# A change to a kernel

A Trainium2 kernel in raw Bass. Each change is traced through the code before it is run; then its result is given, and at the end why.

## The inputs

From the reference program:

~~~python
kernel_name = 'mk_gps_d1_gnn_r8_e12f5e'
~~~

The reference program's inputs, by name, type and shape:

~~~text
x: float32 [1250, 512]
src: int32 [41250]
dst: int32 [41250]
L0_gnn_W_self: float32 [512, 512]
L0_gnn_W_neigh: float32 [512, 512]
L0_gnn_b: float32 [512]
L0_mix_W_qkv: float32 [1536, 512]
L0_mix_b_qkv: float32 [1536]
L0_mix_W_out: float32 [512, 512]
L0_mix_b_out: float32 [512]
L0_ffn_router_w1: float32 [128, 512]
L0_ffn_router_b1: float32 [128]
L0_ffn_router_w2: float32 [8, 128]
L0_ffn_router_b2: float32 [8]
L0_ffn_norm_s_w: float32 [512]
L0_ffn_norm_s_b: float32 [512]
L0_ffn_norm_t_w: float32 [512]
L0_ffn_norm_t_b: float32 [512]
L0_ffn_sp_in_w: float32 [4, 1536, 512]
L0_ffn_sp_in_b: float32 [4, 1536]
L0_ffn_sp_out_w: float32 [4, 512, 512]
L0_ffn_sp_out_b: float32 [4, 512]
L0_ffn_tq_w: float32 [4, 512, 512]
L0_ffn_tq_b: float32 [4, 512]
L0_ffn_tk_w: float32 [4, 512, 512]
L0_ffn_tk_b: float32 [4, 512]
L0_ffn_tv_w: float32 [4, 512, 512]
L0_ffn_tv_b: float32 [4, 512]
L0_ffn_tp_w: float32 [4, 512, 512]
L0_ffn_tp_b: float32 [4, 512]
L0_ffn_cross_in_w: float32 [1536, 512]
L0_ffn_cross_in_b: float32 [1536]
L0_ffn_cross_out_w: float32 [512, 512]
L0_ffn_cross_out_b: float32 [512]
L0_ffn_norm_mlp_w: float32 [512]
L0_ffn_norm_mlp_b: float32 [512]
L0_ffn_mlp_w1: float32 [2048, 512]
L0_ffn_mlp_b1: float32 [2048]
L0_ffn_mlp_w2: float32 [512, 2048]
L0_ffn_mlp_b2: float32 [512]
~~~

## The kernel

This version passes the check below. Parts that the changes do not touch are left out, as marked.

~~~python
import numpy as np
from contextlib import ExitStack
import concourse.bass as bass
from concourse import mybir
F32 = mybir.dt.float32
F32R = mybir.dt.float32r
F16 = mybir.dt.float16
BF16 = mybir.dt.bfloat16
I32 = mybir.dt.int32
ACT = mybir.ActivationFunctionType
ALU = mybir.AluOpType
AX = mybir.AxisListType
NODES, D, HEADS, EXPERTS = 1250, 512, 8, 4
HD = D // HEADS
SCALE = HD ** -0.5
TOK = 125
NT = NODES // TOK
FB = D // 128
NP = 418
# ... lines 20 to 23 left out
NCH = EDGES // (ET * CH)
EPC = ET * CH
WIN = 32
NW = 40
DH = NT * WIN
# ... lines 29 to 34 left out
V_GNN, V_MIX, V_MIXO = 0, 4, 16
V_SW, V_SB, V_TW, V_TB = 20, 24, 28, 32
# ... lines 37 to 44 left out
ROUTE_STEPS = 11
EDGE_KEYS, EDGE_INSIDE, EDGE_BOUNDS, EDGE_DONE = 9, 21, 25, 28
ROW = 64
# ... lines 48 to 54 stand in the diff
    keys = lambda i: [("k", i, p) for p in range(3)]
    turns = lambda i: [("kt", i, b) for b in range(3)]
    rows = lambda kind, *ts: [(kind, t) for t in ts]
    sums = lambda t: [("g", t, x) for x in range(3)]
    order = rows("v", 1, 2, 3) + keys(1) + rows("v", 4, 5) + turns(0) + rows("v", 6, 7, 8, 9) + [("c", 0)] + rows("y", 0)
# ... lines 60 to 71 stand in the diff
    for w in range(NW):
        for slot in range(3):
            while waiting:
                task = waiting[0]
                first = rows_known(task[1]) if task[0] == "g" else least.get(task[:2], 0)
                if first > w or spent + SIDE_COST[task[0]] / 2 > LOAD * (w + (slot + 1) / 3):
                    break
                waiting.pop(0)
                plan[w][slot].append(task)
                placed[task] = w
                spent += SIDE_COST[task[0]]
                if task[0] == "k" and task[2] == 2:
                    least["kt", task[1]], least["c", task[1]] = w + 3, w + 4
    assert not waiting, waiting
    return plan, placed
SIDE_PLAN, SIDE_AT = side_plan()
SIDE_NO = {task: x + 1 for x, task in enumerate(t for t in SIDE_BEFORE + side_order() if t[0] != "g")}
SIDE_TASKS = {x: task for task, x in SIDE_NO.items()}
# ... lines 90 to 101 left out
STEP = [(n, i, h, b) for n in range(PASSES) for i in range(5) for h in range(2) for b in range(blocks_in(n, i))]
STEP_NO = {s: g for g, s in enumerate(STEP)}
# ... lines 104 to 113 left out
OPENING = {n: [("K", n, 0), ("K", n, 1), ("K", n, 2), ("Q", n, 0), ("V", n, 0), ("V", n, 1)] + maxima(n, 0)[0:3] + [("V", n, 2)] + maxima(n, 0)[3:6]
# ... lines 115 to 120 left out
def due_dates():
    due = {}
    for n in range(PASSES):
        for i in range(5):
            gf, tasks = FIRST[n, i], maxima(n, i)
            due["R", n, i] = gf - 4
            for x, task in enumerate(tasks):
# ... lines 128 to 160 left out
    side, at, linear_at = [[] for _ in STEP], {}, -9
# ... lines 162 to 168 left out
        for task in OPENING[n]:
# ... lines 170 to 172 left out
    for g, (n, _, _, _) in enumerate(STEP):
# ... lines 174 to 201 left out
    for task, g in at.items():
# ... lines 203 to 213 left out
        for role, kind, end in (("k", "K", 2), ("v", "V", 2), ("q", "Q", 4)):
# ... lines 215 to 224 left out
    for least, task in sorted(wanted, key=lambda x: x[0]):
# ... lines 226 to 233 left out
def block_order():
    order = [("mk", 0)] + [("mv", j) for j in range(FB)] + [("mk", j) for j in range(1, FB)]
# ... lines 236 to 238 left out
ORDER = block_order()
NO = {name: k for k, name in enumerate(ORDER)}
W_MLP = len(ORDER)
def load_order():
    at = {name: g for g, name in WEIGHTS_AT}
# ... lines 244 to 247 left out
        before = ORDER[k - 3]
# ... lines 249 to 258 left out
    for first, end in ((0, FIRST[8, 0]), (FIRST[8, 0], len(STEP))):
# ... lines 260 to 269 left out
def unit_of(g):
    n, i, h, _ = STEP[g]
    return 10 * n + 2 * i + h
def bank_plan():
    held, banks, before, slot = {}, {}, {}, 0
    opened, order, at = {task for n in OPENING for task in OPENING[n]}, {}, {}
    for entry in STEPS:
# ... lines 277 to 279 left out
        elif kind == "P":
            use = [2 + unit_of(entry[1]) % 2] if STEP[entry[1]][3] == 0 else []
            slot = entry[1] + 1
# ... lines 283 to 286 left out
        else:
            free = [x for x in range(SIDE_BANKS_AT, 8) if not (held.get(x, "-")[0] in "KQF" and at[held[x]] >= slot)]
            use = [min(free, key=lambda x: order.get(x, -1))]
            order[use[0]] = len(banks)
        at[entry] = slot
        banks[entry] = use
        before[entry] = list(dict.fromkeys(held[b] for b in use if b in held))
# ... lines 294 to 297 left out
MAX_NO = {task: x + 1 for x, task in enumerate(t for t in STEPS if t[0] == "M")}
def build(nc, A, out):
    ctx = ExitStack()
    with ctx:
        def sem(name):
            return ctx.enter_context(nc.semaphore(name))
        place = {"end": -(-nc.sbuf_base // 64) * 64}
        def sb(name, shape, dt, pos=None):
            pos = place["end"] if pos is None else pos
            size = 2 if dt in (F16, BF16) else 4
            for s in shape[1:]:
                size *= s
            place["end"] = pos + -(-size // 64) * 64
            assert place["end"] <= nc.sbuf_usable_end, name
            return nc.alloc_sbuf_tensor_at(name, shape, dt, offset=pos)
# ... lines 313 to 316 left out
        mask_half = sb("mask_half", [128, 3 * TOK], BF16)
        vecs = sb("vecs", [128, NVEC], F32)
        sp_vecs = sb("sp_vecs", [128, 16], F32)
# ... lines 320 to 327 stand in the diff
        xa_hi = sb("xa_hi", [128, FB, TP], F32R)
        xa_lo = sb("xa_lo", [128, FB, TP], F32R)
        xb_at = place["end"]
        xb_hi = sb("xb_hi", [128, FB, TP], F32R)
        xb_lo = sb("xb_lo", [128, FB, TP], F32R)
# ... lines 333 to 344 stand in the diff
        iota_h = sb("iota_h", [128, DH], F16)
        win_key = sb("win_key", [128, NW], F32)
        degree = sb("degree", [TOK, NT], F32)
# ... lines 348 to 353 left out
        ln_mv = sb("ln_mv", [TOK, NT, 2], F32)
        ln_r = sb("ln_r", [TOK, 4, 2, NT], F32)
        mix_v = sb("mix_v", [TOK, NT, D], F32, adj1_at)
# ... lines 357 to 363 stand in the diff
        set_lo = sb("set_lo", [128, FB, D], F32R)
        kept_at = place["end"]
        kept = sb("kept", [TOK, NT, D], F32)
        near_at = place["end"]
        near = sb("near", [TOK, NT, D], F32)
        row_mix = sb("row_mix", [128, D], F32R)
        ones_r = sb("ones_r", [128, TOK], F32R)
        bounds_i = sb("bounds_i", [1, 2 * NW], I32)
        assert place["end"] <= work_at
        neigh_hi = sb("neigh_hi", [128, FB, D], F32R, kept_at)
        neigh_lo = sb("neigh_lo", [128, FB, D], F32R)
        assert place["end"] <= near_at
# ... lines 376 to 381 stand in the diff
        dst_i = sb("dst_i", [NCH, EPC], I32)
        src_f = sb("src_f", [NCH, EPC], F32)
# ... lines 384 to 396 left out
        assert place["end"] <= near_at + 4 * NT * (D - 128)
        set_rows = sb("set_rows", [TOK, NT, D], F32, tok_b_at + 20480)
# ... lines 399 to 408 left out
        k_both = [sb("k_both_a", [128, 2, TP], F32R, work_at), sb("k_both_b", [128, 2, TP], F32R)]
# ... lines 410 to 415 left out
        o_plane = sb("o_plane", [128, 2, TP], F32R, place["end"] - 4 * NODES // 64 * 64 - 64)
# ... lines 417 to 428 left out
        assert place["end"] <= feat_at
# ... lines 430 to 451 left out
        assert place["end"] <= post_at + 4 * FB * TP
# ... lines 453 to 455 left out
        ps = ctx.enter_context(nc.psum_tensor("ps", [128, 8, 512], F32))
# ... lines 457 to 468 left out
        s_w_split = sem("s_w_split")
# ... lines 470 to 482 left out
        s_win_free = sem("s_win_free")
# ... lines 484 to 489 left out
        s_side = sem("s_side")
        s_side_out = sem("s_side_out")
        s_kmax = sem("s_kmax")
# ... lines 493 to 498 stand in the diff
        s_agg = sem("s_agg")
        s_degree = sem("s_degree")
# ... lines 501 to 586 left out
        FIRST_ROWS = NT - 1
        XN_AT = {FIRST[11, 4] + 5 + x: (2 * x, 2 * x + 1) for x in range(NT // 2)}
        XB_AT = {3 + 3 * x: x for x in range(2 * FB)}
# ... lines 590 to 595 stand in the diff
            if n < 4:
                return xb_hi[:, n, :], xb_lo[:, n, :]
            if n < 8:
# ... lines 599 to 601 left out
        ROLE_SLOT = {"k": 0, "v": 1, "q": 2}
        OUT_SLOT = [1, 0, 2, 1]
# ... lines 604 to 607 left out
        def _(sp):
# ... lines 609 to 611 left out
            for b, (t0, nt) in enumerate(TB):
                sp.dma_start(tok_a[:, t0:t0 + nt, :], x_dram[:, t0:t0 + nt, :]).then_inc(s_ld_x[b], 16)
            def weights(k, source, slot=None):
                slot = k % 3 if slot is None else slot
                if not (isinstance(k, int) and k < 3):
                    sp.wait_ge(s_w_split, k - 2)
                sp.dma_start(w_raw[:, slot, :], source).then_inc(s_w_raw[slot], 16)
# ... lines 619 to 628 left out
            sp.wait_ge(s_side, SIDE_NO["kt", FB - 1, 2])
            sp.dma_start(q_rows[:, :, :], A["w_gps"][16:20, :, :].rearrange("c p n -> p c n")).then_inc(s_ld_q, 16)
            sp.wait_ge(s_side, SIDE_NO["y", NT - 1])
            sp.dma_start(out_rows[:, :, :], A["w_gps"][20:24, :, :].rearrange("c p n -> p c n")).then_inc(s_ld_out, 16)
            sp.wait_ge(s_side, SIDE_NO["a", FB - 1])
            for t in range(NT):
                if t >= 2:
                    sp.wait_ge(s_kept, t - 1)
                sp.dma_start(x_part[:, t % 2, :], x_dram[:, t, :]).then_inc(s_ld_xp[t % 2], 16)
# ... lines 638 to 651 left out
            first = [e_sp * 16, e_tp * 16, 0]
# ... lines 653 to 660 left out
            for what, *at in LOADS:
                if what == "w" and at[0] == "q" and at[1] >= 8:
                    k, x = NO["q", at[1]], at[1] - 8
                    sp.wait_ge(s_w_split, k - 2)
# ... lines 665 to 689 left out
            def mlp_weights(n):
                if n < 3:
                    sp.wait_ge(s_w_split, W_MLP)
# ... lines 693 to 720 left out
        def _(pool):
# ... lines 722 to 738 left out
            def split_to(k, slot, count, hi, lo):
                pool.wait_ge(s_w_raw[slot], 16 * count)
                if not isinstance(k, int):
                    carry_wait()
                pool.tensor_copy(hi, w_raw[:, slot, :]).then_inc(s_w_hi, 1)
                pool.wait_ge(s_w_hi, k + 1)
                pool.tensor_tensor(lo, w_raw[:, slot, :], f32(hi), ALU.subtract).then_inc(s_w_split, 1)
            def slot_left(role, n):
                if role == "mk" and n == 2:
                    pool.wait_ge(s_side, SIDE_NO["k", 0, 2])
                if role == "k" and n == 0:
                    pool.wait_ge(s_side, SIDE_NO["k", FB - 1, 2])
# ... lines 751 to 764 left out
            def split_next(role, n):
                k = NO[role, n]
                slot_left(role, n)
                slot = k % 3 if role == "mk" else OUT_SLOT[n] if role == "out_t" else ROLE_SLOT[role]
                split_to(k, k % 3, k // 3 + 1, w_hi[:, slot, :], w_lo[:, slot, :])
            def split_rows(role, hi, lo):
                for j in range(FB):
                    k = NO[role, j]
                    split_to(k, k % 3, k // 3 + 1, hi[:, j, :], lo[:, j, :])
            split_next("mk", 0)
            split_rows("mv", set_hi, set_lo)
            for i in range(1, FB):
                split_next("mk", i)
# ... lines 778 to 783 stand in the diff
                pool.wait_ge(s_side_out, SIDE_NO["r", t])
                pool.wait_ge(s_ld_xp[t % 2], 16 * (t // 2 + 1))
                pool.tensor_tensor(kept[:, t, :], kept[:, t, :], x_part[:, t % 2, :], ALU.add).then_inc(s_kept, 1)
            pool.wait_ge(s_x1, 8)
            pool.iota(expert_no_i[:, :], [[0, 2], [1, EXPERTS]], base=-100, channel_multiplier=0).then_inc(s_const, 1)
            def split_fold(j):
                k = NO["fold", j]
                if j == 0:
                    pool.wait_ge(s_xt_st, 32)
                hi, lo = (wo_hi, wo_lo) if j < FB else (wq_hi, wq_lo)
                split_to(k, k % 3, k // 3 + 1, hi[:, j % FB, :], lo[:, j % FB, :])
            def split_out(j):
                k = NO["out_c", j]
                pool.wait_ge(s_q, 60)
                split_to(k, k % 3, k // 3 + 1, wout_hi[:, j, :], wout_lo[:, j, :])
            def split_plane(n, p):
# ... lines 800 to 808 left out
                cols = slice(NP * p, NP * p + NP)
                hi, lo = plane_of(n)
                done = 6 * (n if n < 8 else n - 1) + 2 * p
                pool.tensor_copy(hi[:, cols], feat[:, n % 4, cols]).then_inc(s_plane, 1)
                pool.wait_ge(s_plane, done + 1)
                pool.tensor_tensor(lo[:, cols], feat[:, n % 4, cols], f32(hi[:, cols]), ALU.subtract).then_inc(s_plane, 1)
            def temporal_low(x):
                f, cols = x // 2, slice(NODES // 2 * (x % 2), NODES // 2 * (x % 2 + 1))
# ... lines 817 to 822 left out
                pool.tensor_tensor(xb_lo[:, f, cols], xb_tmp[:, x % 2, :], f32(xb_hi[:, f, cols]), ALU.subtract).then_inc(s_xb_lo, 1)
# ... lines 824 to 826 left out
            pool.wait_ge(s_w_split, NO["v", 0] + 1)
# ... lines 828 to 861 left out
            def split_mlp(n):
                kind, i, r = MLP_BLOCKS[n]
                pool.wait_ge(s_m_raw[n % 3], 16 * (n // 3 + 1))
                if kind == "up":
                    q = 4 * i + r
                    hi, lo = w_hi[:, q % 3, :], w_lo[:, q % 3, :]
# ... lines 868 to 871 left out
                else:
                    hi, lo = (w[:, r, :] for w in down_w(i))
# ... lines 874 to 877 left out
                pool.tensor_copy(hi, w_raw[:, n % 3, :]).then_inc(s_m_hi, 1)
                pool.wait_ge(s_m_hi, n + 1)
                pool.tensor_tensor(lo, w_raw[:, n % 3, :], f32(hi), ALU.subtract).then_inc(s_m_split, 1)
# ... lines 881 to 897 left out
        def _(act):
# ... lines 899 to 901 left out
            def ln_root(n):
                act.wait_ge(s_ln, 8 * n + 3)
                rows = (slice(0, NT), slice(0, FIRST_ROWS), slice(FIRST_ROWS, NT))[n]
                act.activation(ln_r[:, 1, :, rows], ln_r[:, 0, :, rows], ACT.Sqrt).then_inc(s_ln_sqrt, 1)
            def features_in():
                m = 0
                for t0, nt in TB:
                    for f in range(FB):
                        act.wait_ge(s_tr, m + 1)
                        act.activation(xa_hi[:, f, t0 * TOK:(t0 + nt) * TOK], ps[:, X_BANK[m % 4], 0:nt * TOK], ACT.Copy)\
                            .then_inc(s_tr_act, 1)
                        m += 1
            def set_in(m):
                (t0, nt), f = TB[m // FB], m % FB
                span, src = slice(t0 * TOK, (t0 + nt) * TOK), ps[:, TR_BANK[m % 4], 0:nt * TOK]
                act.wait_ge(s_tr, TR2 + m + 1)
                act.activation(xa_hi[:, f, span], src, ACT.Identity, scale=vecs[:, V_SW + f:V_SW + f + 1],
                               bias=vecs[:, V_SB + f:V_SB + f + 1])
# ... lines 920 to 922 left out
                act.activation(z_feat[:, f, span], src, ACT.Copy).then_inc(s_tr_act, 1)
# ... lines 924 to 926 left out
            def side_out(task):
                what, *at = task
                bank = side_bank(task)
                act.wait_ge(s_side, SIDE_NO[task])
                if what == "k":
                    i, p = at
                    cols = min(NP, NODES - NP * p)
                    act.wait_ge(s_ld_vec, 16)
                    ins = act.activation(mix_k[:, i % 2, NP * p:NP * p + cols], ps[:, bank, 0:cols], ACT.Identity,
                                         bias=vecs[:, V_MIX + i:V_MIX + i + 1])
                if what == "v":
                    ins = act.activation(mix_v[:, at[0], :], ps[0:TOK, bank, :], ACT.Copy)
                if what == "kt":
                    t0, nt = TB[at[1]]
                    ins = act.activation(mix_kt[:, t0:t0 + nt, :], ps[0:TOK, bank, 0:nt * 128]
                                         .rearrange("p (t d) -> p t d", d=128), ACT.Copy)
                if what == "c":
                    i = at[0]
                    act.wait_ge(s_krecip, i + 1)
                    for h in range(2):
# ... lines 947 to 954 stand in the diff
                    ins = act.activation(u_col[:, :], ps[:, bank, 0:FB], ACT.Copy)
                if what == "w":
                    act.activation(row_mix[0:1, :], ps[0:1, bank, :], ACT.Copy)
                    act.activation(row_mix[32:33, :], ps[0:1, bank, :], ACT.Copy)
                    ins = act.activation(sum_row[32:33, :], ps[0:1, bank, :], ACT.Copy)
                if what == "m":
                    ins = act.activation(set_hi[:, at[0], :], ps[:, bank, :], ACT.Copy)
                if what == "r":
                    ins = act.activation(kept[:, at[0], :], ps[0:TOK, bank, :], ACT.Copy)
                if what == "s":
                    ins = act.activation(near[:, at[0], :], ps[0:TOK, bank, :], ACT.Copy)
                ins.then_inc(s_side_out, 1)
            act.activation(small[:, 6:7], small[:, 5:6], ACT.Copy).then_inc(s_win_free, 2)
            for task in SIDE_BEFORE:
                side_out(task)
            for w in range(NW):
                for slot in SIDE_PLAN[w]:
                    for task in slot:
# ... lines 973 to 978 stand in the diff
                    if c0 < c1:
                        ins = act.activation(adj[g][:, :, c0 - first:c1 - first], counts[:, :, c0 - w * WIN:c1 - w * WIN], ACT.Copy)
                ins.then_inc(s_win_free, 1)
                if w in KEY_MAX:
                    i = KEY_MAX[w]
                    act.wait_ge(s_kmax, i + 1)
                    act.activation(mix_k[:, i % 2, 0:NODES], mix_k[:, i % 2, 0:NODES], ACT.Exp, bias=key_st[:, i, 0:1],
# ... lines 986 to 993 left out
            act.activation(small[:, 4:5], ps[:, 5, 8:9], ACT.Gelu, bias=vecs[:, V_R1:V_R1 + 1]).then_inc(s_route_act, 1)
# ... lines 995 to 997 left out
            act.activation(route[:, 16:24], route[:, 0:8], ACT.Exp, bias=route[:, 8:9], accum_out=route[:, 9:10])\
# ... lines 999 to 1001 left out
            def temporal_set(x):
                f, cols = x // 2, slice(NODES // 2 * (x % 2), NODES // 2 * (x % 2 + 1))
                if x >= 2:
                    act.wait_ge(s_xb_lo, x - 1)
                act.activation(xb_tmp[:, x % 2, :], z_feat[:, f, cols], ACT.Identity, scale=vecs[:, V_TW + f:V_TW + f + 1],
                               bias=vecs[:, V_TB + f:V_TB + f + 1]).then_inc(s_xb_tmp, 1)
                act.wait_ge(s_xb_tmp, x + 1)
                act.activation(xb_hi[:, f, cols], xb_tmp[:, x % 2, :], ACT.Copy).then_inc(s_xb_hi, 1)
            HALF = [slice(0, 64), slice(64, 128)]
            def key_hi(n, p):
                bias, b0 = BIAS[n // 4]
                col, bank = b0 + n % 4, BANKS["K", n, p][0]
                cols = slice(NP * p, NP * p + NP)
# ... lines 1015 to 1017 left out
                for h, r in enumerate(HALF):
                    ins = act.activation(k_both[h][r, n % 2, cols], ps[r, bank, 0:NP], ACT.Identity, bias=bias[r, col:col + 1])
                ins.then_inc(s_k_hi, 1)
            def key_copy(n, p):
                cols = slice(NP * p, NP * p + NP)
                act.wait_ge(s_k_hi, 3 * n + p + 1)
                for h, r in enumerate(HALF):
                    ins = act.activation(k_both[h][HALF[1 - h], n % 2, cols], f32(k_both[h][r, n % 2, cols]), ACT.Copy)
                ins.then_inc(s_k_both, 1)
            def query_bias(n):
                if n >= 8:
                    return cq_bias, FB + n % 4
                bias, b0 = BIAS[n // 4]
# ... lines 1031 to 1049 left out
            def value_feat(n, p):
                bias, b0 = BIAS[n // 4]
                col, cols = b0 + 8 + n % 4, min(NP, NODES - NP * p)
# ... lines 1053 to 1055 left out
                act.activation(feat[:, n % 4, NP * p:NP * p + cols], ps[:, BANKS["V", n, p][0], 0:cols], ACT.Identity,
                               bias=bias[:, col:col + 1]).then_inc(s_v_feat, 1)
# ... lines 1058 to 1063 left out
            def value_hi(n, b):
# ... lines 1065 to 1070 left out
                act.activation(v_ones[:, n % 2, t0:t0 + nt, 0:3:2, :],
                               ps[0:TOK, BANKS["T", n, b][0], 0:nt * 128].rearrange("p (t h d) -> p t h d", h=2, d=64), ACT.Copy).then_inc(s_turn_in, 1)
            def fold_copy(x):
# ... lines 1074 to 1076 left out
                act.activation(fold_out[:, x % 2, :], ps[:, BANKS["F", x][0], :], ACT.Copy).then_inc(s_fold_act, 1)
# ... lines 1078 to 1105 left out
            for first, end in ((0, FIRST[8, 0]), (FIRST[8, 0], len(STEP))):
                if first:
                    act.wait_ge(s_o, 80)
                    act.wait_ge(s_score, FIRST[8, 0])
                    for p in range(3):
                        cols = slice(NP * p, NP * p + NP)
                        act.activation(plane_of(7)[0][:, cols], feat[:, 3, cols], ACT.Copy).then_inc(s_last_hi, 1)
                    for j in range(FB - 1):
                        act.wait_ge(s_pj_add, j + 1)
                        act.activation(xa_hi[:, j, :], feat[:, j, :], ACT.Copy).then_inc(s_pj_a, 1)
                    for p in range(3):
                        cols = slice(NP * p, NP * p + NP)
                        act.wait_ge(s_pj_add, FB + p)
                        act.activation(xa_hi[:, 3, cols], feat[:, 3, cols], ACT.Copy).then_inc(s_pj_a, 1)
# ... lines 1120 to 1151 left out
            for p in range(3):
                act.activation(oc_hi[:, 3, NP * p:NP * p + NP], feat[:, 3, NP * p:NP * p + NP], ACT.Copy).then_inc(s_oc_hi, 1)
# ... lines 1154 to 1173 left out
            for q in range(4 * MLPQ):
# ... lines 1175 to 1177 left out
                act.activation(flat(mlp_tmp[:, q % 2, :]), wide(3 * (q % 2)), ACT.Gelu,
                               bias=vecs[:, V_M1 + q:V_M1 + q + 1]).then_inc(s_gelu, 1)
        @block.vector
        def _(dve):
# ... lines 1182 to 1193 left out
            def spread_of(n, rows):
# ... lines 1195 to 1200 left out
                dve.tensor_scalar(ln_r[:, 0, 0, rows], ln_mv[:, rows, 1], EPS, None, ALU.add).then_inc(s_ln, 1)
# ... lines 1202 to 1226 left out
            def set_lo_in(m):
# ... lines 1228 to 1235 left out
                dve.tensor_tensor(xa_lo[:, f, span], tmp, f32(xa_hi[:, f, span]), ALU.subtract).then_inc(s_tmp, 1)
# ... lines 1237 to 1250 left out
            step(dve.scalar_tensor_tensor(edge_key[:, :], src_tile[:, :], float(WIN), dst_f[:, :], ALU.mult, ALU.add))
            step(dve.scalar_tensor_tensor(edge_key[:, :], dst_win[:, :], float(WSHIFT - WIN), edge_key[:, :],
                                          ALU.mult, ALU.add))
            assert done[0] == EDGE_KEYS
# ... lines 1255 to 1266 left out
            assert done[0] == EDGE_INSIDE
# ... lines 1268 to 1273 left out
            assert done[0] == EDGE_BOUNDS
# ... lines 1275 to 1281 left out
            assert done[0] == EDGE_DONE
# ... lines 1283 to 1288 left out
            spread_of(0, slice(0, NT))
            scale_of(0, slice(0, NT))
# ... lines 1291 to 1294 left out
            dve.tensor_copy(row_mix[:, :], raw_rows[:, 0, :]).then_inc(s_row, 1)
            dve.tensor_copy(row_gnn[:, :], raw_rows[:, 1, :]).then_inc(s_row, 1)
            dve.memset(raw_ones[:, :], 1.0).then_inc(s_row, 1)
            dve.wait_ge(s_row, 3)
# ... lines 1299 to 1305 stand in the diff
                n = dve.snap(count, min_val=0, max_val=NCH * NW)
                dve.wait_ge(s_hot_free, n + 1)
                for c in range(CH):
# ... lines 1309 to 1316 left out
            def low_part(x):
                dve.wait_ge(s_side_out, SIDE_NO["m", x])
                dve.tensor_tensor(set_lo[:, x, :], ps[:, side_bank(("m", x)), :], f32(set_hi[:, x, :]), ALU.subtract)\
                    .then_inc(s_low_part, 1)
# ... lines 1321 to 1327 stand in the diff
                dve.wait_ge(s_side_out, SIDE_NO["s", t])
                here = near[:, t, :].rearrange("p (h n) -> p h n", h=2)
                dve.scalar_tensor_tensor(here, ps[0:TOK, bank:bank + 2, 0:D // 2], inv_deg[:, t:t + 1], here, ALU.mult, ALU.add)\
# ... lines 1331 to 1337 left out
            for w in range(NW):
                lo = dve.value_load(bounds_i[0:1, w:w + 1], min_val=0, max_val=NCH - 3)
                hi = dve.value_load(bounds_i[0:1, w + NW:w + NW + 1], min_val=3, max_val=NCH)
                if w in KEY_MAX:
                    i = KEY_MAX[w]
                    dve.wait_ge(s_side_out, SIDE_NO["k", i, 2])
# ... lines 1344 to 1356 left out
                with dve.Fori(lo, hi) as p:
# ... lines 1358 to 1363 left out
            assert max(ROW_IN, key=ROW_IN.get) == NT - 2 and ROW_IN[NT - 2] >= NW > ROW_IN[NT - 3]
            ins.then_inc(s_ln, 1)
            early, late = slice(0, FIRST_ROWS), slice(FIRST_ROWS, NT)
# ... lines 1367 to 1385 left out
            dve.tensor_scalar(pool_row[:, :], ps[0:1, 5, :], route[:, 60:61], 1.0 / NODES, ALU.subtract, ALU.mult).then_inc(s_route, 1)
# ... lines 1387 to 1421 left out
            dve.tensor_tensor(bo_parts[:, :, 1], sp_vecs[:, 12:16], f32(bo_parts[:, :, 0]), ALU.subtract).then_inc(s_bo, 1)
            HALF = [slice(0, 64), slice(64, 128)]
            def key_lo(n, p):
                bias, b0 = BIAS[n // 4]
                col, bank = b0 + n % 4, BANKS["K", n, p][0]
                cols = slice(NP * p, NP * p + NP)
# ... lines 1428 to 1434 left out
            def query_lo(n, i):
                bias, b0 = BIAS[n // 4]
                bias, col = (cq_bias, FB + n % 4) if n >= 8 else (bias, b0 + n % 4 + 4)
# ... lines 1438 to 1465 left out
            def unit_out(g):
                n, i, h, _ = STEP[g]
# ... lines 1468 to 1482 left out
            def project_lo(j, cols, done):
                at = slice(NP * cols[0], NP * cols[1])
                dve.wait_ge(s_pj_a, done + 1)
                dve.tensor_tensor(xa_lo[:, j, at], feat[:, j, at], f32(xa_hi[:, j, at]), ALU.subtract).then_inc(s_pj_lo, 1)
# ... lines 1487 to 1494 left out
            def ends(g):
                n, i, _, b = STEP[g]
                return b == blocks_in(n, i) - 1
            for first, end in ((0, FIRST[8, 0]), (FIRST[8, 0], len(STEP))):
                if first:
                    for p in range(3):
                        cols = slice(NP * p, NP * p + NP)
                        hi, lo = plane_of(7)
                        dve.wait_ge(s_last_hi, p + 1)
                        dve.tensor_tensor(lo[:, cols], feat[:, 3, cols], f32(hi[:, cols]), ALU.subtract).then_inc(s_last_lo, 1)
# ... lines 1505 to 1545 left out
            for p in range(3):
                dve.wait_ge(s_oc_hi, p + 1)
                cols = slice(NP * p, NP * p + NP)
                dve.tensor_tensor(oc_lo[:, 3, cols], feat[:, 3, cols], f32(oc_hi[:, 3, cols]), ALU.subtract).then_inc(s_oc_lo, 1)
# ... lines 1550 to 1567 left out
            def scaled(b):
# ... lines 1569 to 1581 left out
                for t in range(t0, t0 + nt):
                    dve.tensor_scalar(tok_z[:, t, :], tok_x[:, t, :], end_mv[:, t, 0:1], end_r[:, 1, t:t + 1],
                                      ALU.subtract, ALU.mult).then_inc(s_z, 1)
# ... lines 1585 to 1609 left out
            for kind, i in MLP_ORDER:
                if kind == "up":
                    for r in range(4):
# ... lines 1613 to 1618 left out
                        dve.tensor_tensor(hid_lo[i % 2][:, r, :], mlp_tmp[:, q % 2, :], f32(hid_hi[i % 2][:, r, :]),
                                          ALU.subtract).then_inc(s_hid, 1)
# ... lines 1621 to 1633 left out
        def _(pe):
# ... lines 1635 to 1658 left out
            def side(task):
# ... lines 1660 to 1663 left out
                n = SIDE_NO[task]
                bank = side_bank(task)
                if n > SIDE_BANKS:
                    pe.wait_ge(s_side_out, n - SIDE_BANKS)
# ... lines 1668 to 1680 stand in the diff
                    k = NO["mk", i]
                    pe.wait_ge(s_w_split, k + 1)
                    pe.wait_ge(s_tr_dve, 12)
                    for c in range(FB):
                        for y, (x, w) in enumerate(parts(xa_hi, xa_lo, w_hi, w_lo)):
                            ins = pe.matmul(ps[:, bank, 0:NP], w[:, k % 3, 128 * c:128 * c + 128], x[:, c, NP * p:NP * p + NP],
                                            start=(c == 0 and y == 0), stop=(c == FB - 1 and y == 2))
                if what == "v":
# ... lines 1689 to 1698 stand in the diff
                    t0, nt = TB[b]
                    pe.wait_ge(s_kexp, i + 1)
                    for t in range(nt):
                        ins = pe.transpose(ps[0:TOK, bank, 128 * t:128 * t + 128],
                                           mix_k[:, i % 2, (t0 + t) * TOK:(t0 + t + 1) * TOK], ident[:, :])
                if what == "c":
                    i = at[0]
                    pe.wait_ge(s_const, 8)
                    pe.wait_ge(s_side_out, max(SIDE_NO["kt", i, 2], SIDE_NO["v", NT - 1]))
# ... lines 1708 to 1710 left out
                if what == "a":
                    i = at[0]
                    pe.wait_ge(s_ld_q, 16)
                    pe.wait_ge(s_side_out, SIDE_NO["c", i])
                    ins = pe.matmul(ps[:, bank, :], context[:, i, :], q_rows[:, i, :], start=True, stop=True)
                if what == "u":
                    pe.wait_ge(s_side_out, SIDE_NO["c", FB - 1])
# ... lines 1718 to 1720 left out
                if what == "w":
                    pe.wait_ge(s_ld_out, 16)
                    pe.wait_ge(s_side_out, SIDE_NO["u",])
                    for i in range(FB):
                        ins = pe.matmul(ps[0:1, bank, :], u_col[:, i:i + 1], out_rows[:, i, :], start=(i == 0), stop=(i == FB - 1))
                if what == "m":
                    f = slice(128 * at[0], 128 * at[0] + 128)
                    pe.wait_ge(s_ld_out, 16)
                    pe.wait_ge(s_side_out, SIDE_NO["a", FB - 1])
                    for i in range(FB):
                        ins = pe.matmul(ps[:, bank, :], a_rows[:, i, f], out_rows[:, i, :], start=(i == 0), stop=(i == FB - 1))
# ... lines 1732 to 1738 stand in the diff
                ins.then_inc(s_side, 1)
            def pooled_row(t):
                if t == 0:
# ... lines 1742 to 1749 left out
                if t == NT - 1:
                    ins.then_inc(s_pool_mm, 1)
            def neighbours(t, part, turns=()):
# ... lines 1753 to 1767 stand in the diff
                        pooled_row(0)
                        pooled_row(1)
                    if x in turns:
# ... lines 1771 to 1773 left out
            for x, src in enumerate((src_low, edge_key)):
# ... lines 1775 to 1791 left out
            def chunk_counts(bank, first, last):
                n = pe.snap(count, min_val=0, max_val=NCH * NW)
                pe.wait_ge(s_hot, n + 1)
                for c in range(CH):
                    row = onehot[:, bass.ds((n % RING) * CH + c, 1), :].rearrange("p o n -> p (o n)")
                    ins = pe.matmul(ps[0:ET, bank, 0:DH], row[:, 0:ET], row[:, ET:ET + DH],
                                    start=(first and c == 0), stop=(last and c == CH - 1), skip_group_check=True)
# ... lines 1799 to 1802 left out
            for w in range(NW):
                lo = pe.value_load(bounds_i[0:1, w:w + 1], min_val=0, max_val=NCH - 3)
                hi = pe.value_load(bounds_i[0:1, w + NW:w + NW + 1], min_val=3, max_val=NCH)
# ... lines 1806 to 1811 left out
                with pe.Fori(lo + 1, hi - 1):
# ... lines 1813 to 1862 left out
            def linear(role, n, x_hi, x_lo, bank, first, width):
                pe.wait_ge(s_w_split, NO[role, n] + 1)
# ... lines 1865 to 1879 left out
            def queries(n, i):
# ... lines 1881 to 1883 left out
                hi, lo = (xb_hi, xb_lo) if n >= 8 else (xa_hi, xa_lo)
                linear("q", n, hi, lo, BANKS["Q", n, i][0], 2 * TOK * i, 2 * TOK).then_inc(s_q, 1)
# ... lines 1886 to 1888 left out
            def fold(x):
                bank = BANKS["F", x][0]
                left(("F", x))
                if x == 0:
                    pe.wait_ge(s_w_split, NO["fold", 2 * FB - 1] + 1)
# ... lines 1894 to 1953 left out
            def product(g):
# ... lines 1955 to 1961 left out
                for x in range(2):
                    kt, cols, last = 2 * b + x, slice(2 * TOK * x, 2 * TOK * (x + 1)), b == blocks_in(n, i) - 1 and x == 1
                    ins = pe.matmul(ps[:, bank, 0:2 * TOK], v_ones[:, n % 2, kt, h:h + 2, :], p_raw[:, g % PR, cols], start=(b == 0 and x == 0), stop=last)
                ins.then_inc(s_pv, 1)
            def project(j, cs):
                slot = OUT_SLOT[j]
                for c in cs:
                    hi, lo = plane_of(4 + c)
# ... lines 1970 to 1977 left out
            for what, *at in STEPS:
# ... lines 1979 to 1996 left out
                if what == "J" and at[0] == 0:
                    left(("J", 0))
                    pe.wait_ge(s_w_split, NO["out_t", 0] + 1)
                    project(0, (0, 1, 2))
                if what == "J" and at[0] == 1:
                    left(("J", 1))
                    pe.wait_ge(s_w_split, NO["out_t", 1] + 1)
# ... lines 2004 to 2006 left out
                    for j in (2, 3):
                        pe.wait_ge(s_w_split, NO["out_t", j] + 1)
                        pe.wait_ge(s_pj_sum, j - 1)
                        project(j, (0, 1, 2, 3)).then_inc(s_pj, 1)
            def rows_by(bank, x_hi, x_lo, t, hi, lo):
                for c in range(FB):
                    for n, (x, w) in enumerate(((x_hi, hi), (x_hi, lo), (x_lo, hi))):
                        ins = pe.matmul(ps[0:TOK, bank, :], x[:, c, t * TOK:(t + 1) * TOK], w[:, c, :],
                                        start=(c == 0 and n == 0), stop=(c == FB - 1 and n == 2))
                return ins
            def proj(t):
# ... lines 2018 to 2021 left out
                rows_by(6 + t % 2, oc_hi, oc_lo, t, wout_hi, wout_lo).then_inc(s_proj, 1)
# ... lines 2023 to 2040 left out
            pe.wait_ge(s_w_split, W_MLP)
# ... lines 2042 to 2060 left out
            for kind, i in MLP_ORDER:
# ... lines 2062 to 2071 left out
                else:
                    pe.wait_ge(s_m_split, block_no(kind, i, 3) + 1)
                    pe.wait_ge(s_hid, 4 * i + 4)
                    for t in range(NT):
# ... lines 2076 to 2080 left out
                        rows_by(6 + t % 2, hid_hi[i % 2], hid_lo[i % 2], t, *down_w(i)).then_inc(s_down, 1)
def kernel(**inputs):
# ... lines 2083 to 2104 left out
    rows = lambda w: np.ascontiguousarray(w).reshape(-1, 128, D)
# ... lines 2106 to 2141 left out
~~~

## The check

Each version is built for the chip and then run in the instruction-level simulator with its race detector on. The run must end, and the outputs must be finite and agree with the reference within bounds. A version can fail by a data race, a semaphore race, a deadlock, NaN or inf, wrong values, a read of memory that it has not written, or a refusal by the build. The simulator fills memory that was never written with NaN and refuses most reads of bytes that still belong to an earlier tile.

## Change 1, to the kernel above

~~~diff
--- before.py
+++ after.py
@@ -48,7 +48,7 @@
 TB = [(0, 4), (4, 4), (8, 2)]
 GROUPS = [(0, 500), (500, 500), (1000, 250)]
 SIDE_BANK, SIDE_BANKS = 2, 4
-LOAD = 6.5
+LOAD = 5.62
 def rows_known(t):
     return -(-TOK * (t + 1) // WIN)
 def side_order():
@@ -60,12 +60,12 @@
     order += keys(2) + turns(1) + rows("y", 1) + [("c", 1)] + rows("y", 2) + keys(3) + rows("y", 3, 4) + turns(2)
     order += rows("y", 5, 6) + [("c", 2)] + rows("y", 7, 8) + turns(3) + rows("y", 9) + rows("s", 0) + [("c", 3)]
     order += rows("s", 1, 2) + rows("a", 0, 1, 2, 3) + [("u",)] + rows("s", *range(3, NT)) + [("w",)] + rows("m", 0, 1, 2, 3)
-    order += sums(0) + rows("r", 0, 1) + sums(1) + rows("r", 2, 3, 4) + sums(2) + rows("r", 5, 6, 7) + sums(3) + rows("r", 8, 9)
+    order += sums(0) + rows("r", 0, 1) + sums(1) + rows("r", 2, 3) + sums(2) + rows("r", 4) + sums(3) + rows("r", 5, 6, 7, 8, 9)
     for t in range(4, NT - 1):
         order += sums(t)
     return order
 SIDE_BEFORE = [("k", 0, p) for p in range(3)] + [("v", 0)]
-SIDE_COST = {"v": 3.0, "k": 2.3, "kt": 0.4, "c": 2.3, "y": 2.8, "s": 3.0, "a": 0.9, "u": 0.5, "w": 3.4, "m": 3.4, "r": 3.0, "g": 2.9}
+SIDE_COST = {"v": 3.0, "k": 2.3, "kt": 0.4, "c": 2.3, "y": 2.8, "s": 3.0, "a": 0.9, "u": 0.5, "w": 3.4, "m": 3.4, "r": 3.0, "g": 1.65}
 def side_plan():
     plan = [[[], [], []] for _ in range(NW)]
     least, placed, spent, waiting = {("kt", 0): 2, ("c", 0): 3}, {}, 0.0, side_order()
@@ -320,8 +320,8 @@
         tp_vecs = sb("tp_vecs", [128, 16], F32)
         small = sb("small", [128, 8], F32)
         pool_tick = sb("pool_tick", [128, 24], F32)
+        w_raw_at = place["end"]
         w_raw = sb("w_raw", [128, 3, BLK], F32)
-        w_hi_at = place["end"]
         w_hi = sb("w_hi", [128, 3, BLK], F32R)
         w_lo = sb("w_lo", [128, 3, BLK], F32R)
         xa_at = place["end"]
@@ -333,12 +333,17 @@
         feat_at = place["end"]
         feat = sb("feat", [128, FB, TP], F32)
         work_at = place["end"]
-        near_rows = sb("near_rows", [TOK, NT, 2, 257], F32, work_at)
+        near_all = sb("near_all", [TOK, NT, D + 2], F32, work_at)
+        near_rows = sb("near_rows", [TOK, NT, D + 2], F32R, work_at)
         tok_b_at = place["end"]
         tok_a = sb("tok_a", [TOK, NT, D], F32, work_at)
         adj1_at = tok_b_at + 20032
         adj2_at = adj1_at + 20480
-        adj = [sb(f"adj{x}", [TOK, NT, n], F32, at) for x, ((_, n), at) in enumerate(zip(GROUPS, (tok_b_at, adj1_at, adj2_at)))]
+        adj = [sb(f"adj{x}", [TOK, NT, n], F32R, at) for x, ((_, n), at) in enumerate(zip(GROUPS, (tok_b_at, adj1_at, tok_b_at)))]
+        near_top = sb("near_top", [TOK, 8, D], F32R, w_raw_at)
+        near_end = sb("near_end", [TOK, 2, D], F32R, adj2_at)
+        x_part = sb("x_part", [TOK, 2, D], F32)
+        place["end"] = adj2_at + 10048
         onehot = sb("onehot", [ET, RING * CH, ET + DH], F16)
         low_t = sb("low_t", [ET, NCH, CH], F32)
         key_t = sb("key_t", [ET, NCH, CH], F32)
@@ -357,7 +362,6 @@
         assert place["end"] <= adj1_at + 20480
         mix_k = sb("mix_k", [128, 2, NODES], F32, adj2_at)
         q_rows = sb("q_rows", [128, FB, D], F32, adj2_at)
-        x_part = sb("x_part", [TOK, 2, D], F32, w_hi_at)
         raw_rows = sb("raw_rows", [128, 2, D], F32, tok_b_at + 20480)
         raw_ones = sb("raw_ones", [128, TOK], F32)
         set_hi = sb("set_hi", [128, FB, D], F32R, xb_at)
@@ -376,6 +380,8 @@
         a_rows = sb("a_rows", [128, FB, D], F32, kept_at)
         out_rows = sb("out_rows", [128, FB, D], F32)
         sum_row = sb("sum_row", [128, D], F32)
+        assert place["end"] <= near_at
+        ones_v = sb("ones_v", [128, TOK], F32R)
         assert place["end"] <= near_at
         mix_kt = sb("mix_kt", [TOK, NT, 128], F32, near_at + 4 * NT * D - 4 * NT * 128)
         src_i = sb("src_i", [NCH, EPC], I32, near_at)
@@ -493,6 +499,8 @@
         s_kexp = sem("s_kexp")
         s_krecip = sem("s_krecip")
         s_one_col = sem("s_one_col")
+        s_near_hi = sem("s_near_hi")
+        s_near_lo = sem("s_near_lo")
         s_low_part = sem("s_low_part")
         s_row_mix = sem("s_row_mix")
         s_kept = sem("s_kept")
@@ -590,6 +598,8 @@
         BIAS = [(sp_vecs, 0), (tp_vecs, 0), (vecs, V_CIN)]
         def side_bank(task):
             return SIDE_BANK + SIDE_NO[task] % SIDE_BANKS
+        def near_hi(t):
+            return near_top[:, t, :] if t < 8 else near_end[:, t - 8, :]
         def sum_bank(t):
             return 6 if t < 4 else 2 + 2 * (t % 3)
         def plane_of(n):
@@ -778,6 +788,15 @@
             split_rows("gn", neigh_hi, neigh_lo)
             pool.wait_ge(s_side, SIDE_NO["v", NT - 1])
             split_rows("gs", set_hi, set_lo)
+            pool.wait_ge(s_side, SIDE_NO["k", FB - 1, 2])
+            pool.wait_ge(s_w_split, NO["gs", FB - 1] + 1)
+            for t in range(NT):
+                pool.wait_ge(s_side_out, SIDE_NO["y", t])
+                if t == 8:
+                    pool.wait_ge(s_side, SIDE_NO["a", FB - 1])
+                pool.tensor_copy(near_hi(t), near_all[:, t, 0:D]).then_inc(s_near_hi, 1)
+                pool.wait_ge(s_near_hi, t + 1)
+                pool.tensor_tensor(near_rows[:, t, 0:D], near_all[:, t, 0:D], f32(near_hi(t)), ALU.subtract).then_inc(s_near_lo, 1)
             pool.wait_ge(s_side_out, SIDE_NO["w",])
             pool.tensor_tensor(row_mix[32:33, :], sum_row[32:33, :], f32(row_mix[32:33, :]), ALU.subtract).then_inc(s_row_mix, 1)
             for t in range(NT):
@@ -947,8 +966,7 @@
                         rows = slice(64 * h, 64 * h + 64)
                         ins = act.activation(context[rows, i, rows], ps[rows, bank, rows], ACT.Copy, scale=key_st[rows, i, 2:3])
                 if what == "y":
-                    ins = act.activation(near_rows[:, at[0], :, 0:D // 2], ps[0:TOK, bank, :].rearrange("p (h n) -> p h n", h=2),
-                                         ACT.Copy)
+                    ins = act.activation(near_all[:, at[0], 0:D], ps[0:TOK, bank, :], ACT.Copy)
                 if what == "a":
                     ins = act.activation(a_rows[:, at[0], :], ps[:, bank, :], ACT.Copy)
                 if what == "u":
@@ -973,6 +991,8 @@
                         if task in SIDE_NO:
                             side_out(task)
                 act.wait_ge(s_win, w + 1)
+                if w == GROUPS[2][0] // WIN:
+                    act.wait_ge(s_agg, 4)
                 counts = ps[0:TOK, w % 2, 0:DH].rearrange("p (t d) -> p t d", d=WIN)
                 for g, (first, n) in enumerate(GROUPS):
                     c0, c1 = max(w * WIN, first), min(w * WIN + WIN, first + n)
@@ -1299,7 +1319,9 @@
             for p, row, x in ((32, row_mix, 0), (96, row_mix, 0), (32, row_gnn, 1)):
                 dve.tensor_tensor(row[p:p + 1, :], raw_rows[p:p + 1, x, :], f32(row[p:p + 1, :]), ALU.subtract).then_inc(s_row, 1)
             dve.tensor_copy(ones_r[:, :], raw_ones[:, :]).then_inc(s_row, 1)
-            dve.memset(near_rows[:, :, :, D // 2:D // 2 + 1], 1.0).then_inc(s_one_col, 1)
+            dve.tensor_copy(ones_v[0:64, :], raw_ones[0:64, :]).then_inc(s_one_col, 1)
+            dve.memset(f32(ones_v[64:128, :]), 0.0).then_inc(s_one_col, 1)
+            dve.memset(f32(near_rows[:, :, D:D + 2]), 1.0).then_inc(s_one_col, 1)
             count = dve.alloc_register("hot_count")
             dve.reg_mov(count, 0)
             def chunk_rows(w, p):
@@ -1321,7 +1343,7 @@
             def sum_in(t):
                 bank = sum_bank(t)
                 dve.wait_ge(s_agg, t + 1)
-                dve.tensor_scalar(degree[:, t:t + 1], ps[0:TOK, bank, D // 2:D // 2 + 1], 1.0, None, ALU.max).then_inc(s_degree, 1)
+                dve.tensor_scalar(degree[:, t:t + 1], ps[0:TOK, bank + 1, D // 2:D // 2 + 1], 1.0, None, ALU.max).then_inc(s_degree, 1)
                 dve.wait_ge(s_degree, 2 * t + 1)
                 dve.reciprocal(inv_deg[:, t:t + 1], degree[:, t:t + 1]).then_inc(s_degree, 1)
                 dve.wait_ge(s_degree, 2 * t + 2)
@@ -1668,13 +1690,13 @@
                     if SIDE_TASKS[n - SIDE_BANKS][0] == "m":
                         pe.wait_ge(s_low_part, SIDE_TASKS[n - SIDE_BANKS][1] + 1)
                 parts = lambda x_hi, x_lo, w_hi, w_lo: ((x_hi, w_hi), (x_hi, w_lo), (x_lo, w_hi))
-                def rows_by(t, hi, lo, bias=None, rows=33):
+                def rows_by(t, hi, lo, bias=None, ones=ones_r):
                     for c in range(FB):
                         for y, (x, w) in enumerate(parts(xa_hi, xa_lo, hi, lo)):
                             ins = pe.matmul(ps[0:TOK, bank, :], x[:, c, t * TOK:(t + 1) * TOK], w[:, c, :],
                                             start=(c == 0 and y == 0), stop=(bias is None and c == FB - 1 and y == 2))
                     if bias is not None:
-                        ins = pe.matmul(ps[0:TOK, bank, :], ones_r[0:rows, :], bias[0:rows, :], start=False, stop=True)
+                        ins = pe.matmul(ps[0:TOK, bank, :], ones[:, :], bias[:, :], start=False, stop=True)
                     return ins
                 if what == "k":
                     i, p = at
@@ -1689,10 +1711,10 @@
                     pe.wait_ge(s_w_split, NO["mv", FB - 1] + 1)
                     pe.wait_ge(s_row, 7)
                     pe.wait_ge(s_tr_dve, 12)
-                    ins = rows_by(at[0], set_hi, set_lo, row_mix)
+                    pe.wait_ge(s_one_col, 2)
+                    ins = rows_by(at[0], set_hi, set_lo, row_mix, ones_v)
                 if what == "y":
                     pe.wait_ge(s_w_split, NO["gn", FB - 1] + 1)
-                    pe.wait_ge(s_one_col, 1)
                     ins = rows_by(at[0], neigh_hi, neigh_lo)
                 if what == "kt":
                     i, b = at
@@ -1732,7 +1754,7 @@
                 if what == "r":
                     pe.wait_ge(s_low_part, FB)
                     pe.wait_ge(s_row_mix, 1)
-                    ins = rows_by(at[0], set_hi, set_lo, row_mix, 97)
+                    ins = rows_by(at[0], set_hi, set_lo, row_mix)
                 if what == "s":
                     pe.wait_ge(s_w_split, NO["gs", FB - 1] + 1)
                     ins = rows_by(at[0], set_hi, set_lo, row_gnn)
@@ -1753,15 +1775,21 @@
                 bank = sum_bank(t)
                 if part == 0:
                     pe.wait_ge(s_win_free, 2 + rows_known(t))
-                    pe.wait_ge(s_side_out, SIDE_NO["y", NT - 1] if t < 4 else len(SIDE_NO))
+                    pe.wait_ge(s_near_lo, NT)
+                    pe.wait_ge(s_one_col, 3)
+                    if t >= 4:
+                        pe.wait_ge(s_side_out, len(SIDE_NO))
                     before = [x for x in range(t) if sum_bank(x) == bank]
                     if before:
                         pe.wait_ge(s_sum_in, before[-1] + 1)
                 cols = slice(TOK * t - GROUPS[t // 4][0], TOK * t - GROUPS[t // 4][0] + TOK)
                 for x in ((0, 1, 2, 3), (4, 5, 6), (7, 8, 9))[part]:
                     for h in range(2):
-                        ins = pe.matmul(ps[0:TOK, bank + h, 0:257 - h], adj[t // 4][:, x, cols], near_rows[:, x, h, 0:257 - h],
-                                        start=(x == 0), stop=(x == NT - 1))
+                        half = slice(D // 2 * h, D // 2 * (h + 1))
+                        pe.matmul(ps[0:TOK, bank + h, 0:D // 2 + 2 * h], adj[t // 4][:, x, cols], near_rows[:, x, D // 2 * h:D // 2 + (D // 2 + 2) * h],
+                                  start=(x == 0), stop=False)
+                        ins = pe.matmul(ps[0:TOK, bank + h, 0:D // 2], adj[t // 4][:, x, cols], near_hi(x)[:, half],
+                                        start=False, stop=(x == NT - 1))
                     if x == NT - 1:
                         ins.then_inc(s_agg, 1)
                     if turns and x == 3:
~~~

### Trace

1. The hunks, in order.
- `LOAD` becomes 5.62. The cost of `"g"` becomes 1.65, and `r` tasks move behind `sums(2)` and `sums(3)`.
- `w_raw_at` replaces `w_hi_at`.
- `near_all` (F32) and `near_rows` (F32R) share `work_at`, with rows of D+2. `adj` becomes F32R and `adj[2]` moves to `tok_b_at`. `near_top` goes at `w_raw_at`, `near_end` and `x_part` at `adj2_at`.
- `ones_v` follows `sum_row`. Semaphores `s_near_hi` and `s_near_lo` are new, with a helper `near_hi`.
- Pool gains a split loop over ten tiles. ACT's `y` writes `near_all`, and ACT waits `s_agg` at window 31.
- DVE writes `ones_v` and the pad columns. The degree comes from `bank + 1`.
- PE bias matmuls use 128 rows. Each neighbour half is now two F32R matmuls.

2. The plan. Before the sums the costs add to 27 + 20.7 + 4.8 + 9.2 + 28 + 30 + 3.6 + 0.5 + 3.4 + 13.6 = 140.8. After that: `sums(0)` 145.75, r0-1 151.75, `sums(1)` 156.7, r2-3 162.7, `sums(2)` 167.65, r4 170.65, `sums(3)` 175.6, r5-9 190.6, `sums(8)` 215.35. Capacity is 5.62 × 40 = 224.8, so `assert not waiting` holds: the last part needs 214.525 / 5.62 = 38.17, window 38 slot 0.

3. Can ACT's `act.wait_ge(s_agg, 4)` at `w == 31` hang? The last part of `sums(3)` needs (173.95 + 0.825) / 5.62 = 31.10. Window 30 slot 2 offers 31.0, so it lands in window 31 slot 0. ACT waits `s_win` 32 first, meaning PE has ended window 31, and PE issued that part inside window 31. The value 4 therefore does not depend on a later ACT drain, and this wait closes. It also orders the reuse: `adj[0]` is read only by t = 0..3, whose fourth `s_agg` precedes the first write of `adj[2]`, columns 1000 and up, in window 31.

4. Do the bank 6 waits cross? `sums(1)`, `sums(2)` and `sums(3)` each wait `s_sum_in` of the one before. Their first parts fall at 27.15 (w27), 29.10 (w29 slot 0) and 30.51 (w30 slot 1). The last parts of `sums(0..2)` fall at w25, w27 and w29 slot 2. The tight pair is 29 to 30. How `ROW_IN` derives from `SIDE_AT` is left out, as is `RING`. The assert wants `ROW_IN[8] >= 40 > ROW_IN[7]`. The last parts of t = 7 and t = 8 are at w37 and w38, so an offset of two gives 39 and 40 and satisfies it. If `sum_in` had that offset too, DVE would reach `sum_in(2)` in its window 31 while PE stands in window 30. That would need the ring to hold the rest of window 30's chunks. The printed lines do not settle it.

5. Later banks: t = 5 and t = 8 share bank 6, t = 4 and t = 7 bank 4. `sums(7)` starts at 36.70 against t = 4 ending in w34. `sums(8)` starts at 37.58 against t = 5 ending in w35. Two windows lie between them, and `rows_known(8)` = 36 is respected.

6. Space. `near_rows` is 10 × 514 × 4 = 20,560 bytes, the same as 10 × 2 × 257 × 4, so `tok_b_at` stays. `near_end` and `x_part` take 4,096 each, 8,192 of the 10,048 kept by the reset of `place["end"]`. `near_top` takes 16,384 bytes. With BLK = 512 (the matching tiles are FB × D) the three weight buffers are 18,432, so it ends inside `w_lo`. `ones_v` begins at `kept_at` + 18,432 and ends below the 20,480 limit, clear of `neigh_lo`, which ends at 16,384.

7. Who still uses the bytes of `near_top`? Pool waits `SIDE_NO["k", FB - 1, 2]`, the last matmul on `w_hi`, and `s_w_split` through `gs`, the last raw split. Could SP refill `w_raw` while sums still read? The expert loads index with `e_sp` and `e_tp`, so they follow routing. The lines from 638 to 651, between the `x_part` loop and those loads, are left out. Pool's later splits stand behind `s_x1` 8. No printed write crosses.

8. `near_end` lies over `mix_k` and `q_rows`. Pool waits `SIDE_NO["a", FB - 1]` at t = 8, and `x_part` loads wait on the same task. That task reads `q_rows` last and follows every `kt`. It closes.

9. The Pool loop. `tensor_copy(near_hi(t), near_all...)` waits `s_side_out` of `y`, which ACT raises on completion. The subtraction waits `s_near_hi` t+1, as the Trainium skill asks on the GPSIMD page for Pool results read by Pool. Its in-place output has the same start and step as its first input. Operands are all SBUF. PE waits `s_near_lo` 10. Could Pool hang? It needs `y` and `a`, both before `u`, and `s_row_mix` follows, needed only by `r`. No cycle.

10. Pad columns. DVE writes columns 512 and 513. ACT writes 0:512 and Pool 0:512, so nothing overwrites them; PE waits `s_one_col` 3. With h = 1 the slice is 256:514, 258 wide; with h = 0 it is 0:256. The degree lands in `bank + 1` column 256, as `sum_in` reads.

11. Accumulation. The low matmul with `start` at x = 0 clears the bank and writes 258 columns. The high matmul adds 256. Columns 256 and 257 get ten additions of the counts. The last matmul with `stop` covers only 256 columns; by the Trainium skill's PSUM page `last_mm` has no effect, so the value is right. Whether a builder check cares is not stated. High plus low is the sum split, and integer counts suit F32R.

12. The biases. `r` used rows up to 97 and now uses 128. `v` needs rows 64 and above removed, and `ones_v` is 1 for 0:64, 0 for 64:128, awaited with `s_one_col` 2. `s` with `row_gnn` now includes rows 33 to 127; these must be zero in `raw_rows`, whose fill is left out. DVE copies all 128 rows, so they are written. `ones_v` lies under `kept[:, 9, :]`, written by `r` 9, long after the last `v`.

13. Legality. The memsets write F32R tensors through `f32(...)`, whereas `ones_r` is made by `tensor_copy`. A builder that wants rounded producers might refuse this; the Trainium skill states no such rule, and both 0.0 and 1.0 are exact.

14. Weighing. No certain fault appears. The riskiest new access is the write of `adj[2]` over `adj[0]`, closed by `act.wait_ge(s_agg, 4)` and by `sums(3)` ending in window 31 slot 0. Remaining doubts are the ring in step 4, the F32R memset in step 13 and the zero rows in step 12. The forecast is a pass, with a build refusal or a hang as the next likeliest ends.

Verdict before the run: it passes the check (chance of passing: 66 in 100).

### Result

The version failed with a data race.

~~~text
RaceCondition: Single-core race (core 0)
WRITE(adj1_71) without proper synchronization with prior op READ(mix_v_90) which is PE instruction #724, but this WRITE is only synchronized with PE instructions through #723.
Prior Instruction I-15457 :  PE Matmult wait:S[s_side_out]>=46 out=[dt.float32@ps_set+1536:[[4096, 128], [1, 128]]] in=[dt.float32@mix_v_90_set+384:[[5120, 125], [1, 128]], dt.float32@mix_kt_108_set:[[1280, 125], [1, 128]]] start_tensor_calc=True stop_tensor_calc=False tile_size=(128, 128) tile_position=(0, 0) 
Current Instruction I-1772 : ACT Activation out=[dt.float32r@adj1_71_set:[[5000, 125], [500, 10], [1, 12]]] in=[dt.float32@ps_set+532:[[4096, 125], [32, 10], [1, 12]], 0, 1, 0] func=ActivationFunctionType.Copy  update:S[s_win_free]++1
~~~

## Trying a fix

ACT writes `adj[1]` columns 0:12 (500 to 511, window 15) while PE #724 may still read `mix_v`, which lies at `adj1_at`. Offset 384, bank 3 and the wait for 46 (`kt` 3, 2) name `("c", 3)`, task 49. Before it the costs add to 90.4. With `LOAD` 6.5, 91.55 / 6.5 = 14.08 put it in window 14; with 5.62 it is 16.29, window 16 slot 0, so ACT's `side_out` no longer precedes the write. The new `LOAD` set this off. The repair here is to put `("c", 3)` in window 15 or earlier. Only `("s", 0)`, cost 3.0, needs to go behind it: 88.55 / 5.62 = 15.76 is window 15 slot 2, and `least` is 11 + 4 = 15. A bare ACT wait would instead ask for work of a later window. Other printed readers of `mix_v` are `c` 0 to 2, by window 13.

~~~diff
--- before.py
+++ after.py
@@ -59,5 +59,5 @@
     order = rows("v", 1, 2, 3) + keys(1) + rows("v", 4, 5) + turns(0) + rows("v", 6, 7, 8, 9) + [("c", 0)] + rows("y", 0)
     order += keys(2) + turns(1) + rows("y", 1) + [("c", 1)] + rows("y", 2) + keys(3) + rows("y", 3, 4) + turns(2)
-    order += rows("y", 5, 6) + [("c", 2)] + rows("y", 7, 8) + turns(3) + rows("y", 9) + rows("s", 0) + [("c", 3)]
+    order += rows("y", 5, 6) + [("c", 2)] + rows("y", 7, 8) + turns(3) + rows("y", 9) + [("c", 3)] + rows("s", 0)
     order += rows("s", 1, 2) + rows("a", 0, 1, 2, 3) + [("u",)] + rows("s", *range(3, NT)) + [("w",)] + rows("m", 0, 1, 2, 3)
     order += sums(0) + rows("r", 0, 1) + sums(1) + rows("r", 2, 3) + sums(2) + rows("r", 4) + sums(3) + rows("r", 5, 6, 7, 8, 9)
~~~

ACT now drains `("c", 3)` in window 15, and its `s_side` wait follows the last read of `mix_v`, before the first write of `adj[1]`. The task keeps its wait for 46 and gets bank 2; `("s", 0)` follows as task 49 in window 16. The total cost and the places of the sums stay. Left are faults hidden behind this one: the ring near windows 30 and 31, and the weight buffers under `near_top`. A pass is likelier than not. Chance of passing: 73 in 100.

The patched version failed with a data race.

~~~text
RaceCondition: Serialization hazard (Pool instruction with Q7 core 2 reading SBUF partitions 32-47 then Pool instruction with Q7 core 0 reading SBUF partitions 32-47): the earlier instruction is Pool instruction #67 and engine Pool is only synchronized with Pool instructions through #66 when the current instruction issues; two Q7 cores both reading, or both writing, the same 16 SBUF partitions at the same time can corrupt data and hang the Pool engine (seen on trn2 hardware). Make the Pool engine wait for the earlier instruction's completion before it issues the current one.
Earlier instruction:
I-831 :  PL TensorTensor wait:S[s_near_hi]>=10 out=[dt.float32r@near_rows_68_set+4626:[[5140, 125], [1, 512]]] in=[dt.float32@near_all_67_set+4626:[[5140, 125], [1, 512]], dt.float32@near_end_74_set+512:[[1024, 125], [1, 512]]] op=AluOpType.subtract  update:S[s_near_lo]++1
Current instruction:
[cut]
~~~

### A second try, on top of the first

The first fault is gone: no message about `mix_v` is left, and another fault that it hid shows. Pool #67 is the subtraction for t = 9: offset 4626 is 9 × 514, `near_end` offset 512 is its second row. It starts at partition 0, so core 2 reads partitions 32-47. The current instruction is cut; core 0 on those partitions fits the next one printed, the `row_mix[32:33, :]` subtraction, whose operands start at 32. Before it Pool waits only `s_side_out` of `w`, which does not need `s_near_lo`; `s_near_hi` 10 covers Pool only through #66. The change put its loop there without a closing wait. The repair needs a wait or an explicit drain before the shifted start; a wait for `s_near_lo` NT supplies it. The loop's own operands all start at 0, and the later `kept` adds follow `row_mix` through `s_row_mix` and `r`.

~~~diff
--- before.py
+++ after.py
@@ -798,4 +798,5 @@
                 pool.wait_ge(s_near_hi, t + 1)
                 pool.tensor_tensor(near_rows[:, t, 0:D], near_all[:, t, 0:D], f32(near_hi(t)), ALU.subtract).then_inc(s_near_lo, 1)
+            pool.wait_ge(s_near_lo, NT)
             pool.wait_ge(s_side_out, SIDE_NO["w",])
             pool.tensor_tensor(row_mix[32:33, :], sum_row[32:33, :], f32(row_mix[32:33, :]), ALU.subtract).then_inc(s_row_mix, 1)
~~~

The ten subtractions raise `s_near_lo` to 10, so Pool cannot issue the instruction at partition 32 before #67 has completed. The wait is on Pool's own earlier work, which needs only `y` and `a` tasks, so it closes no cycle. No space or count changes. Left are later faults that neither run may have reached: the ring near windows 30 and 31, and left-out users of the bytes under `near_top`. A pass is likelier than not. Chance of passing: 75 in 100.

The patched version passed the check.

The run confirms both patches together in the check, not on a chip. ACT's wait for c3 now precedes the `adj[1]` write, and Pool completes its subtractions first, so both faults are cured. Given up are c3's place behind `("s", 0)` and Pool's overlap at `row_mix`. The second forecast's "needs only `y` and `a` tasks" is false: the loop also waits `SIDE_NO["k", FB - 1, 2]` and `NO["gs", FB - 1] + 1`. An assert that c3 stays within window 15 would guard the plan.

## Why change 1 failed

Engines run independently unless a semaphore orders them, as the Trainium skill's architecture overview states. ACT's wait for a side task's last matmul stands in the window that the plan gives the task, so before the change c3's window 14 alone protected the bytes. A chip could feed c3 overwritten values.

The second fault has its own rule. The skill's GPSIMD page says that consecutive Pool instructions are no barrier between Q7 cores. Before the change the last Pool splits ahead of `row_mix` were those of `gs`; every `s` task waits for their `s_w_split`, and `w` comes later, so Pool's wait for `w` covered them.

The trace in hindsight. Step 2 fell short. Its figures are right, but it added all the costs before the sums to "140.8" in one lump and tested only `assert not waiting` and the sums, as if a lower `LOAD` endangered only the end of the plan. It never placed c3, and no step held `mix_v` against the first `adj1` write. Step 3 did this deadline test for `adj[2]`, but for that buffer alone. Its "PE issued that part inside window 31" rests on no printed line, though its window arithmetic is right.

Step 9 checked each Pool pair inside the loop and asked about hangs, but did not look at the next Pool instruction after it, whose start partition differs and which waits for nothing that covers the last subtraction. It also gives the GPSIMD page's rule too widely: the page asks for a wait where a Pool instruction reads partitions that a different core wrote, and inside the loop both instructions start at partition 0, so the same core serves the same partitions.

Step 4's ring doubt did not come true: the patched version keeps the same windows for the sums and passes. Step 13's refusal did not occur, and step 12's zero rows gave no failure either. Step 14's "No certain fault appears" is false: it weighed the write of `adj[2]` over `adj[0]`, while the first fault was the write of `adj[1]` over `mix_v`.

To carry over. When a pacing constant of a static schedule changes, place each last reader of a reused buffer again and compare its window with the window of the first overwrite, especially where only the plan orders the two engines. When Pool work is inserted, check the start partitions of the Pool instructions on both sides of it as well.
